# A change to a kernel

A Trainium2 kernel in raw Bass. Each change is traced through the code before it is run; then its result is given, and at the end why.

## The inputs

The reference program's inputs, by name, type and shape:

~~~text
L0_attn_x: float32 [8, 512, 128]
L0_attn_Wq: float32 [128, 128]
L0_attn_bq: float32 [128]
L0_attn_Wdown: float32 [128, 32]
L0_attn_bdown: float32 [32]
L0_attn_Wup: float32 [32, 256]
L0_attn_bup: float32 [256]
L0_attn_Wout: float32 [128, 128]
L0_attn_bout: float32 [128]
L0_ffn_ln1_weight: float32 [128]
L0_ffn_ln1_bias: float32 [128]
L0_ffn_ln2_weight: float32 [128]
L0_ffn_ln2_bias: float32 [128]
L0_ffn_qkv_weight: float32 [192, 128]
L0_ffn_proj_weight: float32 [128, 128]
L0_ffn_router_weight: float32 [128, 8]
L0_ffn_moe_w1: float32 [8, 128, 256]
L0_ffn_moe_w2: float32 [8, 256, 128]
~~~

## The kernel

This version passes the check below. Parts that the changes do not touch are left out, as marked.

~~~python
from contextlib import ExitStack
import numpy as np
import concourse.bass as bass
from concourse import mybir
F32 = mybir.dt.float32
BF16 = mybir.dt.bfloat16
U32 = mybir.dt.uint32
ALU = mybir.AluOpType
ACT = mybir.ActivationFunctionType
AX_X = mybir.AxisListType.X
P = 128
S, T, D = 8, 512, 128
TT = T // P
NT = S * TT
H, HD = 16, 8
LAT = 32
G, QH = 4, 4
GW = (QH + 2) * HD
QKV = G * GW
E, FF, TOPK = 8, 256, 2
FH = FF // P
CAP = int(np.ceil(S * T * TOPK / E * 1.25))
CT = CAP // P
SLOTS = E * CAP
HALVES = NT * E // P
EPS = 1e-5
# ... lines 27 to 44 stand in the diff
    slots_d = nc.dram_tensor("slot_rows", (SLOTS + S * T * TOPK, ROW), F32, kind="Internal").ap()
    expert_d = nc.dram_tensor("expert_rows", (SLOTS + TOPK * CAP, D), F32, kind="Internal").ap()
    with ExitStack() as ctx:
        def sb(name, shape, dt=F32):
            return ctx.enter_context(nc.sbuf_tensor(name, shape, dt))
        def ps(name, shape, dt=F32):
            return ctx.enter_context(nc.psum_tensor(name, shape, dt))
        def sem(name):
            return ctx.enter_context(nc.semaphore(name))
        def room(of, at, *shape):
            n = int(np.prod(shape))
            names = [f"a{k}" for k in range(len(shape))]
            return of[:, at:at + n].rearrange(f"p ({' '.join(names)}) -> p {' '.join(names)}", **dict(zip(names, shape)))
        first = dict(identf=identf, ln1w=ln1w, wqkv=wqkv, ln1b=ln1b, wrouter=wrouter, ln2w=ln2w)
        later = dict(wdown=wdown, bdown=bdown, wq=wq, bq=bq, wupk=wupk, wupv=wupv, wproj=wproj, ln2b=ln2b,
                     wout=wout, bout=bout.rearrange("(o d) -> o d", o=1), ones1=ones1, rev8=rev8, ebase=ebase, dump=dump, tri=tri, allones=allones, earlier=earlier)
        sizes = dict(identf=[P, P], ln1w=[P, 1], ln1b=[P, 1], wqkv=[P, QKV], wdown=[P, LAT], bdown=[LAT, 1], wq=[P, D], bq=[1, D],
# ... lines 62 to 68 stand in the diff
        m33 = sb("m33", [LAT + 1, P])
        eps = sb("eps", [P, 2])
        xn_all = sb("xn_all", [P, TT, S, D])
        rows_all = sb("rows_all", [P, TT * S * ROW])
        block_q = room(rows_all, 0, TT, G, S, QH * HD)
        block_kv = sb("block_kv", [P, TT, S, ZQ - D])
        z2x = room(rows_all, 0, TT, S, ROW)
        xr = room(rows_all, 0, S, TT, D)
        qkv_h = sb("qkv_h", [P, 3, S, TT * D])
        q_all, k_all, v_all = (qkv_h[:, i] for i in range(3))
        prod = sb("prod", [P, 6 * H * H * HD])
        prodA, prodB, prodC = (room(prod, i * 2 * H * H * HD, 2, H * H * HD) for i in range(3))
        zeros = room(prodC[:, 1, :], 0, 1, ROW)
        score = sb("score", [P, 2, TT * H * H])
        hmax = sb("hmax", [P, 2, TT * H])
        hsum = sb("hsum", [P, 2, TT * H])
        stat = sb("stat", [P, NT, 6])
        rows_of = "mean spread dev dev_z inv inv_z off off_z dif sq ratio mean2 dev2 inv2 off2".split()
# ... lines 87 to 94 stand in the diff
        less0, only0 = room(flat, 7168, P), room(flat, 7296, P)
        wqkv_s, router_s = room(flat, 7424, QKV), room(flat, 7616, E)
        spread2, spread2b, wprojT = room(flat, 7680, P), room(flat, 7808, P), room(flat, 7936, P)
        rlog = room(flat, 8064, NT, E)
        rtmp = room(flat, 8320, NT, E)
        xe = room(flat, 0, 2, CT, ROW)
        xeT = room(flat, 2 * CT * ROW, CAP)
        hT = room(flat, 2 * CT * ROW + CAP, FH, CAP)
        ye = room(flat, 2 * CT * ROW + 3 * CAP, 2, CT, D)
        w1_sb = room(flat, 2 * CT * ROW + 5 * CAP, 2, FF)
        w2_sb = room(flat, 2 * CT * ROW + 5 * CAP + 2 * FF, 2, FH, D)
        yg = room(flat, 0, S, TT, TOPK, D)
        aoT = sb("aoT", [P, T])
        prodB_C = room(prod, 2 * H * H * HD, 4, H * H * HD)
        value_buf = [prodB_C[:, a, :] for a in range(TT)]
        UNIT = S * (S + 1) // 2 * QH * HD
        def from_key(kind, par, t):
            at = (t * S - t * (t - 1) // 2) * QH * HD
            return room(prod, (2 * kind + par) * 2 * UNIT, 2, UNIT)[:, :, at:at + (S - t) * QH * HD]
# ... lines 114 to 117 left out
        logit = sb("logit", [P, NT, E])
        best = sb("best", [P, TOPK, NT])
        onehot = room(flat, 2048, TOPK, NT, E)
        place = room(flat, 2560, NT, E)
        kept = room(flat, 2816, NT, E)
        placed = room(flat, 3072, TOPK, NT, E)
        tmp1 = sb("tmp1", [P, NT])
        slot = sb("slot", [P, TOPK, NT])
        other = sb("other", [P, TOPK, NT])
        gate = sb("gate", [P, TOPK, NT])
        ebase1 = sb("ebase1", [P, E])
        gate_e, to_e, none_e = sb("gate_e", [P, 2, CT]), sb("to_e", [P, 2, CT]), sb("none_e", [P, 2, CT])
        to_at = sb("to_at", [P, 2, CT], U32)
        tot16 = sb("tot16", [P, NT * E], BF16)
        mask16 = sb("mask16", [P, NT, E], BF16)
        scatter_at = sb("scatter_at", [P, TOPK, NT], U32)
        banks = ps("banks", [P, 8 * T])
        bank = [banks[:, i * T:(i + 1) * T] for i in range(8)]
        smax = bank[VALUE_BANK][:, S * G * HD:S * G * HD + 2 * S * QH].rearrange("p (l m) -> p l m", l=2)
        names = """first_in consts_in filled folds_made scaled_made wz_ready wz_kept lat_ready lat_kept wx_ready wx_kept
            router_made turned_w_kept router_ready router_kept wpx_kept
            moments spread_done dev_done off_done zb_done zb_part xn_done turned turn_kept piece_ready piece_kept ratio_done
# ... lines 140 to 146 stand in the diff
        x_in = [sem(f"x_in{i}") for i in range(TT)]
        w_in, ye_out, y_out = ([sem(f"{n}{i}") for i in range(2)] for n in ("w_in", "ye_out", "y_out"))
        moe_in = [sem(f"moe_in{i}") for i in range(S)]
        xe_in = [sem(f"xe_in{i}") for i in range(2 * 3)]
        block = ctx.enter_context(nc.Block())
        def wait_past(eng, name, count):
            if count > 0:
                eng.wait_ge(W[name] if isinstance(name, str) else name, count)
        n_first, n_consts = 16 * len(first), 16 * len(later)
# ... lines 156 to 158 left out
        def mrow(name, h, end=None):
            return mom[:, rows_of.index(name), h * S:(end or h + 1) * S]
        def turn_of(kind, h, g):
            k = TURNS.index((kind, h, g))
            return k + 1, bank[k % 2]
        def piece_of(kind, i, j):
# ... lines 165 to 173 stand in the diff
            return block_kv[:, h, t, 2 * par * 2 * HD:2 * (par + 1) * 2 * HD].rearrange("p (l w) -> p l w", l=2)[:, :, 0:HD]
        def block_value(h, par, t):
# ... lines 176 to 191 stand in the diff
                                         v.rearrange("p (g d) -> p g d", g=H).unsqueeze(1).broadcast_to([P, H, H, HD]), ALU.mult)
            return eng.tensor_tensor(value_buf[a].rearrange("p (h d g) -> p h d g", g=H, h=H),
                                     p.unsqueeze(2).broadcast_to([P, H, HD, H]),
                                     v.rearrange("p (d g) -> p d g", g=H).unsqueeze(1).broadcast_to([P, H, HD, H]), ALU.mult)
        @block.sync
        def _(sp):
            def load_x(h):
                sp.dma_start(xn_all[:, h], x.rearrange("s (a p) d -> p a s d", p=P)[:, h]).then_inc(x_in[h], 16)
            load_x(0)
            for n, src in first.items():
                sp.dma_start(C[n][:], src).then_inc(W["first_in"], 16)
            for h in range(1, TT):
                load_x(h)
            for n, src in later.items():
                sp.dma_start(C[n][:], src).then_inc(W["consts_in"], 16)
            sp.wait_ge(W["zero_done"], 1)
            for k in range(CT):
                sp.dma_start(slots_d[k * E * P:(k + 1) * E * P, :].rearrange("(p a) d -> p a d", p=P),
                             zeros.broadcast_to([P, E, ROW])).then_inc(W["zero_out"], 16)
            for s in range(S):
                sp.dma_start(expert_d[1 + s * E * P:1 + (s + 1) * E * P, :].rearrange("(p a) d -> p a d", p=P),
                             zeros[:, :, 0:D].broadcast_to([P, E, D])).then_inc(W["zero_rows"], 16)
            def load_weights(e):
                sp.dma_start(w1_sb[:, e % 2], w1[e]).then_inc(w_in[e % 2], 16)
                sp.dma_start(w2_sb[:, e % 2], w2[e].rearrange("(f p) d -> p f d", p=P)).then_inc(w_in[e % 2], 16)
            def load_rows(e):
                for q, (at, n) in enumerate(chunks):
                    sp.dma_start(xe[:, e % 2, at // P:(at + n) // P], slots_d[e * CAP + at:e * CAP + at + n, :]
                                 .rearrange("(a p) d -> p a d", p=P)).then_inc(xe_in[3 * (e % 2) + q], 16)
            load_weights(0)
# ... lines 222 to 228 stand in the diff
            for e in range(E - 2):
                sp.wait_ge(W["part_kept"], PARTS * e + 3)
                sp.wait_ge(W["told"], e + 1)
                load_rows(e + 2)
                sp.wait_ge(W["part_ready"], PARTS * (e + 1))
                load_weights(e + 2)
            for par in range(2):
                sp.wait_ge(ye_out[par], 16 * CT * (E // 2))
            for s in range(S):
                sp.dma_start(yg[:, s].rearrange("p a k d -> p a (k d)"),
                             expert_d[1 + s * T * TOPK:1 + (s + 1) * T * TOPK, :].rearrange("(a p k) d -> p a (k d)", p=P, k=TOPK)).then_inc(moe_in[s], 16)
            for s in range(S):
                if s < POOL_GATES:
                    sp.wait_ge(W["pool_res"], s + 1)
                else:
                    sp.wait_ge(W["res_done"], s - POOL_GATES + 1)
                sp.dma_start(out[s].rearrange("(a p) d -> p a d", p=P), xr[:, s]).then_inc(y_out[s % 2], 16)
            for par in range(2):
                sp.wait_ge(y_out[par], 16 * (S // 2))
        @block.vector
        def _(dve):
# ... lines 250 to 252 left out
            V.memset(eps[:, 1:2], EPS * EPS)
            V.memset(zb[:, :, :, 0:1], 1.0)
            V.memset(m33[LAT:LAT + 1], 0.0).then_inc(W["filled"], 1)
            V.memset(only0, 0.0)
# ... lines 257 to 263 stand in the diff
                dve.wait_ge(W[name], count[name])
            def rows_seen(h):
                for s in range(S):
                    i = V.bn_stats(stat[:, h * S + s, :], xn_all[:, h, s, :])
                i.then_inc(W["moments"], 1)
                count["moments"] += 1
            def spreads(h, end, mean, dev, done):
                J = slice(h * S, end * S)
                dve.wait_ge(W["moments"], count["moments"])
# ... lines 273 to 275 left out
                link("moments", V.tensor_tensor(sq, stat[:, J, 2], stat[:, J, 5], ALU.add))
                V.tensor_scalar(mean, mean, 0.5, None, ALU.mult)
                link("moments", V.tensor_tensor(dif, dif, dif, ALU.mult))
                V.scalar_tensor_tensor(dev, dif, float(D // 4), sq, ALU.mult, ALU.add).then_inc(W[done], 1)
            def scales(h, end, nth):
                dve.wait_ge(W["dev_done"], nth)
                at = rows_of.index("inv")
                J = slice(h * S, end * S)
                link("moments", V.reciprocal(mom[:, at:at + 2, J], mom[:, at - 2:at, J]))
# ... lines 285 to 299 left out
            def fold():
                dve.wait_ge(W["first_in"], n_first)
                V.tensor_scalar(keep[:], C["identf"][:, 0:1], -1.0, 1.0, ALU.mult, ALU.add)
                V.tensor_copy(only0[:, 0:1], C["ln1b"][:])
                V.tensor_scalar(less0, C["identf"][:], C["identf"][:, 0:1], None, ALU.subtract).then_inc(W["folds_made"], 1)
# ... lines 305 to 318 left out
            def scores_of_unit(u):
                par = u % 2
                wait_past(dve, "s_diff", u)
                wait_past(dve, "pv_prod", u - 1)
                for t in reversed(range(S)):
# ... lines 324 to 330 left out
                V.tensor_tensor(sc2[par], sc, smax.unsqueeze(3).broadcast_to([P, 2, S * QH, S]), ALU.subtract).then_inc(W["s_diff"], 1)
            def values_of_unit(u):
                h, par = u // 2, u % 2
                dve.wait_ge(W["s_exp"], u + 1)
                wait_past(dve, "unit_kept", u - 1)
# ... lines 336 to 343 left out
                i.then_inc(W["pv_prod"], 1)
                dve.wait_ge(W["s_sum"], u + 1)
                V.reciprocal(ssum[par], ssum[par]).then_inc(W["s_rsum"], 1)
            def keep_unit(u):
# ... lines 348 to 352 left out
                for l in range(2):
                    at = (2 * par + l) * QH * HD
# ... lines 355 to 357 left out
                i.then_inc(W["unit_kept"], 1)
# ... lines 359 to 362 left out
            def residual(h):
                dve.wait_ge(W["piece_kept"], piece_of("qkv", h, 0)[0])
                J = slice(h * S, (h + 1) * S)
                V.tensor_tensor(rlog[:, J], block_kv[:, h, :, QKV - D:], mrow("ratio", h).unsqueeze(2).broadcast_to([P, S, E]), ALU.mult).then_inc(W["row_of_logits"], 1)
# ... lines 367 to 370 left out
                i.then_inc(W["h1_done"], 1)
# ... lines 372 to 375 left out
                i.then_inc(W["proj_read"], 1)
                dve.wait_ge(W["h1_done"], h + 1)
# ... lines 378 to 380 left out
            def centred(h, end):
                J = slice(h * S, end * S)
                dve.wait_ge(W["router_kept"], 1)
                dve.wait_ge(W["proj_read"], end)
                step(V.tensor_tensor(rtmp[:, J], wide(mrow("mean2", h, end)), each(router[:, 0:E], (end - h) * S), ALU.mult))
                step(V.tensor_tensor(rtmp[:, J], rlog[:, J], rtmp[:, J], ALU.subtract))
            def choices(h, end, nth):
                J, n = slice(h * S, end * S), (end - h) * S
# ... lines 389 to 395 left out
                for k in range(TOPK):
# ... lines 397 to 400 left out
                    step(V.tensor_tensor(t8, t8, each(C["rev8"][:], n), ALU.mult))
# ... lines 402 to 419 left out
            V.tensor_scalar(ebase1[:], C["ebase"][:], 1.0, None, ALU.add)
# ... lines 421 to 426 left out
            dump = C["dump"][:].rearrange("p (k n) -> p k n", k=TOPK)
# ... lines 428 to 448 left out
            step(V.tensor_tensor(flat_ne(placed), flat_ne(onehot), kept.rearrange("p n e -> p (n e)").unsqueeze(1).broadcast_to([P, TOPK, NT * E]), ALU.mult))
            step(V.tensor_reduce(slot[:], placed, AX_X, ALU.add))
            step(V.tensor_scalar(other[:], slot[:], 0.0, None, ALU.is_equal))
            step(V.scalar_tensor_tensor(placed[:, 0, 0:TOPK * NT // E].rearrange("p n e -> p (n e)").rearrange("p (k n) -> p k n", k=TOPK), dump, 1.0, other[:], ALU.add, ALU.mult))
            behind = placed[:, 0, 0:TOPK * NT // E].rearrange("p n e -> p (n e)").rearrange("p (k n) -> p k n", k=TOPK)
            V.scalar_tensor_tensor(scatter_at[:], slot[:], -1.0, behind, ALU.add, ALU.add).then_inc(W["index_done"], 1)
# ... lines 455 to 465 stand in the diff
                src = rows(score[:, s % 2])
                own(V.tensor_reduce(hmax[:, s % 2], src, AX_X, ALU.max))
                V.tensor_tensor(src, src, hmax[:, s % 2].unsqueeze(2).broadcast_to([P, TT * H, H]), ALU.subtract).then_inc(W["row_diff"], 1)
            def totals(s):
                dve.wait_ge(W["row_exp"], s + 1)
# ... lines 471 to 483 stand in the diff
                    dve.wait_ge(W["pv_summed"], 2 * PE_PV.index(s) + 2)
                    src = bank[HEAD_BANK]
                else:
                    src = k_all[:, s]
                V.tensor_tensor(k_all[:, s].rearrange("p (m d) -> p m d", d=HD), src.rearrange("p (m d) -> p m d", d=HD),
                                hsum[:, s % 2].unsqueeze(2).broadcast_to([P, TT * H, HD]), ALU.mult).then_inc(W["ao_done"], 1)
            def gated(s):
                dve.wait_ge(W["silu_done"], s + 1)
                dve.wait_ge(W["attn_done"], s + 1)
                V.tensor_tensor(v_all[:, s, :], v_all[:, s, :], q_all[:, s, :], ALU.mult).then_inc(W["gate_done"], 1)
                dve.wait_ge(W["gate_done"], s - POOL_GATES + 1)
                dve.wait_ge(W["tail_in"], 16)
                V.tensor_tensor(xr[:, s], xr[:, s], v_all[:, s, :].rearrange("p (a d) -> p a d", a=TT), ALU.add).then_inc(W["res_done"], 1)
# ... lines 497 to 500 left out
            for s in range(S):
# ... lines 502 to 505 left out
                if s - 1 in PE_PV:
# ... lines 507 to 510 left out
                if s not in PE_PV:
                    normalize(s)
            for s in range(POOL_GATES, S):
                gated(s)
        @block.tensor
        def _(pe):
            M = nc.tensor
            def turn(kind, h, g, src):
                k, dst = turn_of(kind, h, g)
                wait_past(pe, "turn_kept", k - 2)
                for a in range(TT):
                    i = M.transpose(dst[:, a * P:(a + 1) * P], src[:, g * TT + a, :], C["identf"][:])
# ... lines 523 to 527 left out
            M.matmul(bank[5][:, 0:QKV], less0, wqkv_s, start=True, stop=False)
            M.matmul(bank[5][:, 0:QKV], only0, C["wqkv"][:], start=False, stop=True)
            M.matmul(bank[5][:, QKV:ZQ], less0, router_s, start=True, stop=True).then_inc(W["wz_ready"], 1)
# ... lines 531 to 535 left out
            def project_rows(h, pieces):
                for j in pieces:
                    k, dst = piece_of("qkv", h, j)
                    pe.wait_ge(W["turn_kept"], turn_of("z", h, j // 2)[0])
                    wait_past(pe, "piece_kept", bank_free(k - 1))
                    for i in range(2):
                        m = M.matmul(dst[:, i * ZQ:(i + 1) * ZQ], zT[:, h % 2, (2 * j + i) * P:(2 * j + i + 1) * P], wz[:], start=True, stop=True)
                    m.then_inc(W["piece_ready"], 1)
# ... lines 544 to 551 left out
            M.matmul(bank[5][0:LAT, 0:D], C["wdown"][:], less0, start=True, stop=True)
            M.transpose(bank[5][:, D:2 * D], C["wproj"][:], C["identf"][:]).then_inc(W["lat_ready"], 1)
            M.matmul(bank[6][:, 0:D], less0, C["wq"][:], start=True, stop=False)
            M.matmul(bank[6][:, 0:D], C["identf"][0:1, :], C["bq"][:], start=False, stop=True)
            pe.wait_ge(W["lat_kept"], 1)
            M.matmul(bank[6][:, D:2 * D], m33[:], C["wupk"][:], start=True, stop=True)
            M.matmul(bank[6][:, 2 * D:3 * D], m33[:], C["wupv"][:], start=True, stop=True).then_inc(W["wx_ready"], 1)
            pe.wait_ge(W["router_made"], 1)
            M.matmul(bank[7][:, 0:E], spread2, C["wrouter"][:], start=True, stop=True)
            M.matmul(bank[7][:, E:2 * E], spread2b, C["wrouter"][:], start=True, stop=True)
            pe.wait_ge(W["turned_w_kept"], 1)
            M.matmul(bank[7][:, 2 * E:3 * E], wprojT, router_s, start=True, stop=True).then_inc(W["router_ready"], 1)
# ... lines 564 to 567 left out
            def value_sums(u):
                par = u % 2
                pe.wait_ge(W["piece_kept"], S)
                pe.wait_ge(W["pv_prod"], u + 1)
                wait_past(pe, "unit_kept", u)
                total = bank[SUM_BANK].rearrange("p (l m d) -> p l m d", l=2, d=HD)
                for t in range(S):
                    i = M.matmul(total[:, :, t * QH:, :], C["identf"][:], from_key(1, par, t).rearrange("p l (m d) -> p l m d", d=HD),
                                 start=(t == 0), stop=(t == S - 1))
                i.then_inc(W["pv_ready"], 1)
            def turn_block(h):
                pe.wait_ge(W["unit_kept"], 2 * h + 2)
                for g in range(2):
                    turn("b", h, g, block_out[:, h % 2])
            def project_block(h):
                if h == 0:
                    pe.wait_ge(W["wpx_kept"], 1)
                    pe.wait_ge(W["wx_kept"], 1)
                wait_past(pe, "proj_read", h)
                wait_past(pe, "h1_done", h)
                for b, lo, hi in PROJ_GROUPS:
                    pe.wait_ge(W["turn_kept"], turn_of("b", h, 0 if hi <= TT else 1)[0])
# ... lines 590 to 604 stand in the diff
            turn_normed(0)
            turn_twice_normed(3)
            turn_block(0)
            value_sums(2)
            project_block(0)
# ... lines 610 to 617 left out
            value_sums(5)
            turn_normed(3)
            turn_block(2)
            value_sums(6)
            project_block(2)
# ... lines 623 to 628 stand in the diff
            for h in range(HALVES):
                i = M.matmul(bank[1][:, h * P:(h + 1) * P], mask[:, h * P:(h + 1) * P], C["allones"][:], start=True, stop=True)
            i.then_inc(W["tot_ready"], 1)
            M.matmul(bank[0][:, 0:NT * E], C["tri"][:], mask, start=True, stop=False)
            pe.wait_ge(W["tot_kept"], 1)
            for h in range(HALVES):
                i = M.matmul(bank[0][:, 0:NT * E], tot16[:, h * P:(h + 1) * P], C["earlier"][:, h * NT * E:(h + 1) * NT * E],
                             start=False, stop=(h == HALVES - 1))
            i.then_inc(W["pos_ready"], 1)
            def expert(e):
                par = e % 2
                def free(k):
                    if PARTS * e + k >= BANKS:
                        pe.wait_ge(W["part_kept"], PARTS * e + k - BANKS + 1)
                    return bank[k % BANKS]
                for q in range(3):
                    dst = free(q)
                    pe.wait_ge(xe_in[3 * par + q], 16 * (e // 2 + 1))
                    for a in range(4 * q, min(4 * q + 4, CT)):
                        i = M.transpose(dst[:, (a % 4) * P:(a % 4 + 1) * P], xe[:, par, a, 2:2 + D], C["identf"][:])
                    i.then_inc(W["part_ready"], 1)
                pe.wait_ge(w_in[par], 32 * (e // 2 + 1))
                for f in range(FH):
                    for m, (at, n) in enumerate(chunks):
                        dst = free(3 + 3 * f + m)
                        pe.wait_ge(W["part_kept"], PARTS * e + m + 1)
                        M.matmul(dst[:, 0:n], w1_sb[:, par, f * P:(f + 1) * P], xeT[:, at:at + n],
                                 start=True, stop=True).then_inc(W["part_ready"], 1)
                for q in range(3):
                    dst = free(3 + 3 * FH + q)
                    pe.wait_ge(W["part_kept"], PARTS * e + 3 + 3 * (FH - 1) + q + 1)
                    for a in range(4 * q, min(4 * q + 4, CT)):
                        for f in range(FH):
                            i = M.matmul(dst[:, (a % 4) * P:(a % 4 + 1) * P], hT[:, f, a * P:(a + 1) * P],
                                         w2_sb[:, par, f, :], start=(f == 0), stop=(f == FH - 1))
                    i.then_inc(W["part_ready"], 1)
            def sum_values(s, p):
                n = PE_PV.index(s)
                pe.wait_ge(W["pv_made"], 2 * n + p + 1)
                wait_past(pe, "ao_done", PE_PV[n - 1] + 1 if n else 0)
                for g in range(H):
                    i = M.matmul(bank[HEAD_BANK][:, 2 * p * D:2 * (p + 1) * D].rearrange("p (a h d) -> p a h d", a=2, h=H), C["identf"][:],
                                 prodB_C[:, 2 * p:2 * p + 2].rearrange("p a (h g d) -> p g a h d", g=H, h=H)[:, g], start=(g == 0), stop=(g == H - 1))
                i.then_inc(W["pv_summed"], 1)
            def attention_out(s):
                pe.wait_ge(W["ao_done"], s + 1)
                wait_past(pe, "attn_done", s)
                for a in range(TT):
                    i = M.transpose(bank[OUT_BANK][:, a * P:(a + 1) * P], k_all[:, s, a * D:(a + 1) * D], C["identf"][:])
                i.then_inc(W["ao_ready"], 1)
                pe.wait_ge(W["aoT_done"], s + 1)
                M.matmul(bank[OUT_BANK].rearrange("p (a d) -> p a d", a=TT), C["ones1"][:], C["bout"][:].unsqueeze(1).broadcast_to([1, TT, D]), start=True, stop=False)
                for a in range(TT):
                    i = M.matmul(bank[OUT_BANK][:, a * D:(a + 1) * D], aoT[:, a * P:(a + 1) * P], C["wout"][:], start=False, stop=(a == TT - 1))
                i.then_inc(W["attn_ready"], 1)
            def tail_sum(s):
                wait_past(pe, "silu_done", s - BANKS + 1)
                dst = bank[s % BANKS].rearrange("p (a d) -> p a d", a=TT)
                M.matmul(dst, C["identf"][:], xn_all[:, :, s, :], start=True, stop=False)
                pe.wait_ge(moe_in[s], 16)
# ... lines 689 to 720 stand in the diff
            for s in range(POOL_GATES, S):
                tail_sum(s)
        @block.scalar
        def _(act):
            A = nc.scalar
# ... lines 726 to 738 left out
            def keep_turned(kind, h, g, dst):
                k, src = turn_of(kind, h, g)
                act.wait_ge(W["turned"], k)
                A.copy(dst[:, g * T:(g + 1) * T], src[:]).then_inc(W["turn_kept"], 1)
            def keep_z(h):
                if h >= 2:
                    act.wait_ge(W["piece_ready"], piece_of("qkv", h - 2, 0)[0])
                for g in range(2):
                    keep_turned("z", h, g, zT[:, h % 2])
            def keep_qkv(h, pieces):
                for j in pieces:
                    k, src = piece_of("qkv", h, j)
                    act.wait_ge(W["piece_ready"], k)
                    two = src[:, 0:2 * ZQ].rearrange("p (a c) -> p a c", a=2)
                    A.copy(block_q[:, h, :, 2 * j:2 * j + 2, :].rearrange("p g a c -> p a g c"), two[:, :, 0:D].rearrange("p a (g c) -> p a g c", g=G))
                    A.copy(block_kv[:, h, 2 * j:2 * j + 2, :], two[:, :, D:]).then_inc(W["piece_kept"], 1)
            def keep_normed(h):
                for g in range(2):
                    k, src = turn_of("x", h, g)
                    act.wait_ge(W["turned"], k)
                    A.activation(v_all[:, g * TT:(g + 1) * TT, h * D:(h + 1) * D], src[:].rearrange("p (s d) -> p s d", s=TT), ACT.Identity,
                                 bias=C["identf"][:, 0:1], scale=keep[:]).then_inc(W["turn_kept"], 1)
            def keep_block(h):
# ... lines 762 to 779 stand in the diff
                A.copy(bank[VALUE_BANK][:, 0:S * G * HD].rearrange("p (s g d) -> p s g d", s=S, g=G),
                       block_kv[:, h, :, 0:QKV - D].rearrange("p s (g w) -> p s g w", g=G)[:, :, :, HD:]).then_inc(W["v_placed"], 1)
            def exponentials_of_unit(u):
                act.wait_ge(W["s_diff"], u + 1)
# ... lines 784 to 800 left out
            A.activation(wqkv_s, C["wqkv"][:], ACT.Copy, scale=C["ln1w"][:])
            A.activation(router_s, C["wrouter"][:], ACT.Copy, scale=C["ln2w"][:]).then_inc(W["scaled_made"], 1)
            twice_normed(0)
            act.wait_ge(W["wz_ready"], 1)
            A.copy(wz[:, 0:D].rearrange("p (g c) -> p g c", g=G), bank[5][:, 0:QKV].rearrange("p (g c) -> p g c", g=G)[:, :, 0:QH * HD])
            A.copy(wz[:, D:QKV].rearrange("p (g c) -> p g c", g=G), bank[5][:, 0:QKV].rearrange("p (g c) -> p g c", g=G)[:, :, QH * HD:])
            A.copy(wz[:, QKV:], bank[5][:, QKV:ZQ]).then_inc(W["wz_kept"], 1)
# ... lines 808 to 823 left out
            A.copy(m33[0:LAT, 1:], bank[5][0:LAT, 1:D])
            A.copy(m33[0:LAT, 0:1], C["bdown"][:]).then_inc(W["lat_kept"], 1)
            A.activation(spread2, C["identf"][:], ACT.Identity, bias=C["ln2w"][:], scale=0.0)
            A.activation(spread2b, C["identf"][:], ACT.Identity, bias=C["ln2b"][:], scale=0.0).then_inc(W["router_made"], 1)
            A.copy(wprojT, bank[5][:, D:2 * D]).then_inc(W["turned_w_kept"], 1)
# ... lines 829 to 836 stand in the diff
            A.copy(wpx[:, D:], bank[7][:, 2 * E:3 * E]).then_inc(W["wpx_kept"], 1)
            exponentials_of_unit(2)
            keep_qkv(2, (1, 0))
            place_values(1)
# ... lines 841 to 859 left out
            exponentials_of_unit(7)
            keep_block(2)
            second_roots(0, TT - 1, 1)
            keep_block(TT - 1)
# ... lines 864 to 869 stand in the diff
            A.activation(gate[:, 1, :], tmp1[:], ACT.Exp).then_inc(W["route_exp"], 1)
            def exponentials(s):
                act.wait_ge(W["row_diff"], s + 1)
                A.activation(score[:, s % 2, :], score[:, s % 2, :], ACT.Exp, scale=SCALE).then_inc(W["row_exp"], 1)
            def expert(e):
                par = e % 2
                wait_past(act, "part_ready", PARTS * e)
                for m, (at, n) in enumerate(chunks):
                    act.wait_ge(W["part_ready"], PARTS * e + m + 1)
                    A.activation(xeT[:, at:at + n], bank[m % BANKS][:, 0:n], ACT.Identity, bias=C["ln2b"][:], scale=C["ln2w"][:]).then_inc(W["part_kept"], 1)
                for f in range(FH):
                    for m, (at, n) in enumerate(chunks):
                        k = 3 + 3 * f + m
                        act.wait_ge(W["part_ready"], PARTS * e + k + 1)
                        A.activation(hT[:, f, at:at + n], bank[k % BANKS][:, 0:n], ACT.Gelu_apprx_tanh).then_inc(W["part_kept"], 1)
                act.wait_ge(W["gate_known"], e + 1)
                wait_past(act, ye_out[par], 16 * CT * (e // 2))
                for q in range(3):
                    k = 3 + 3 * FH + q
                    act.wait_ge(W["part_ready"], PARTS * e + k + 1)
                    for a in range(4 * q, min(4 * q + 4, CT)):
                        i = A.activation(ye[:, par, a, :], bank[k % BANKS][:, (a % 4) * D:(a % 4 + 1) * D], ACT.Copy, scale=gate_e[:, par, a:a + 1])
                    i.then_inc(W["part_kept"], 1)
            def keep_attention(s):
                act.wait_ge(W["ao_ready"], s + 1)
                wait_past(act, "attn_ready", s)
                A.copy(aoT[:], bank[OUT_BANK]).then_inc(W["aoT_done"], 1)
                act.wait_ge(W["attn_ready"], s + 1)
                A.copy(q_all[:, s, :], bank[OUT_BANK]).then_inc(W["attn_done"], 1)
            def gates(s):
# ... lines 900 to 914 stand in the diff
            for e in range(E):
                expert(e)
                if e in OUT_AFTER:
# ... lines 918 to 929 stand in the diff
            for s in range(POOL_GATES, S):
                gates(s)
        @block.gpsimd
        def _(pool):
            Q = nc.gpsimd
            def key_products(u):
# ... lines 936 to 938 left out
                for t in reversed(range(S)):
                    pool.wait_ge(W["piece_kept"], piece_of("qkv", h, t // 2)[0])
                    Q.tensor_tensor(from_key(0, par, t).rearrange("p l (m d) -> p l m d", d=HD), q[:, :, t * QH:],
                                    block_key(h, par, t).unsqueeze(2).broadcast_to([P, 2, (S - t) * QH, HD]), ALU.mult).then_inc(W["qk_prod"], 1)
# ... lines 943 to 953 left out
            def read_slots(e):
# ... lines 955 to 964 left out
                Q.tensor_tensor(none_e[:, par], none_e[:, par], C["dump"][:, par * NT:par * NT + CT], ALU.mult).then_inc(W["to_known"], 1)
# ... lines 966 to 979 left out
            for s in range(POOL_GATES):
                pool.wait_ge(W["silu_done"], s + 1)
                pool.wait_ge(W["attn_done"], s + 1)
                Q.tensor_tensor(v_all[:, s, :], v_all[:, s, :], q_all[:, s, :], ALU.mult).then_inc(W["pool_gate"], 1)
                pool.wait_ge(W["pool_gate"], s + 1)
                Q.tensor_tensor(xr[:, s], xr[:, s], v_all[:, s, :].rearrange("p (a d) -> p a d", a=TT), ALU.add).then_inc(W["pool_res"], 1)
def kernel(L0_attn_x, L0_attn_Wq, L0_attn_bq, L0_attn_Wdown, L0_attn_bdown, L0_attn_Wup, L0_attn_bup, L0_attn_Wout,
# ... lines 987 to 991 left out
    wup = np.concatenate([np.asarray(L0_attn_Wup), np.asarray(L0_attn_bup)[None]]).reshape(LAT + 1, H, 2, HD)
    col = lambda v: np.asarray(v).reshape(-1, 1)
    own = np.ascontiguousarray
    freq = (1.0 / 10000.0 ** (np.arange(0, HD, 2, dtype=np.float32) / np.float32(HD))).astype(np.float32)
    angle = (np.arange(T, dtype=np.float32)[:, None] * freq).reshape(TT, P, 1, 1, HD // 2).transpose(1, 0, 2, 3, 4)
    table = lambda first, second: own(np.broadcast_to(np.concatenate([first, second], 3), (P, TT, H, 2, HD // 2)), np.float32).reshape(P, TT * D)
    bf16 = ml_dtypes.bfloat16
    token = np.arange(NT)[None, None, :] * P + np.arange(P)[:, None, None]
    arrays = dict(
        x=np.asarray(L0_attn_x), wq=np.asarray(L0_attn_Wq), bq=np.asarray(L0_attn_bq)[None], wdown=np.asarray(L0_attn_Wdown),
        bdown=col(L0_attn_bdown), wupk=own(wup[:, :, 0].reshape(LAT + 1, D)), wupv=own(wup[:, :, 1].transpose(0, 2, 1)).reshape(LAT + 1, D),
# ... lines 1003 to 1008 left out
        earlier=own(np.kron(np.triu(np.ones((NT, NT), np.float32), 1), np.eye(E, dtype=np.float32))
                    .reshape(HALVES, P, NT * E).transpose(1, 0, 2)).reshape(P, -1).astype(bf16),
        tri=np.triu(np.ones((P, P), np.float32), 1).astype(bf16), allones=np.ones((P, P), bf16),
# ... lines 1012 to 1021 left out
~~~

## The check

Each version is built for the chip and then run in the instruction-level simulator with its race detector on. The run must end, and the outputs must be finite and agree with the reference within bounds. A version can fail by a data race, a semaphore race, a deadlock, NaN or inf, wrong values, a read of memory that it has not written, or a refusal by the build. The simulator fills memory that was never written with NaN and refuses most reads of bytes that still belong to an earlier tile.

## Change 1, to the kernel above

~~~diff
--- before.py
+++ after.py
@@ -27,18 +27,20 @@
 SCALE = float(1.0 / np.sqrt(np.float32(HD)))
 NEG = -3.0e38
 TURNS = [(kind, int(h), g) for kind, h in ("z0", "z1", "z2", "x0", "z3", "b0", "x1", "b1", "x2", "x3", "b2", "b3") for g in range(2)]
-PIECES = [("qkv", h, j) for h in range(TT) for j in reversed(range(S // 2))] + [("px", s, a) for s in range(S) for a in range(TT)]
+PIECES = [("qkv", h, j) for h in range(TT) for j in reversed(range(S // 2))]
 PIECE_BANK, VALUE_BANK, SUM_BANK = 2, 3, 4
 PROJ_GROUPS = [(5, 0, 3), (6, 3, 6), (7, 6, 8)]
 PQ = D + E
 ZQ = QKV + E
 PE_PV = [0, 1, 2]
-BANKS = 4
+Q_BANK = (2, 3, 2, 5, 3, 5, 3, 5)
+V_BANK = (4, 1, 4, 4, 6, 4, 6, 4)
+BANKS = 3
 HEAD_BANK, OUT_BANK = 6, 7
 ROW = D + 4
 FIRST, SECOND = slice(0, D + 2), slice(2, ROW)
-EXPONENTIAL_AFTER = {0: 3, 2: 4, 5: 5}
-OUT_AFTER = {0: 1, 1: 2, 4: 3, 6: 4}
+EXPONENTIAL_AFTER = {0: 3, 2: 4, 4: 5, 7: 6}
+OUT_AFTER = {0: 1, 2: 2, 3: 3, 5: 4}
 POOL_GATES = S - 2
 def build(nc, x, wq, bq, wdown, bdown, wupk, wupv, wout, bout, ln1w, ln1b, ln2w, ln2b,
           wqkv, wproj, wrouter, w1, w2, cos, sin, identf, ones1, tri, allones, rev8, ebase, dump, earlier, out):
@@ -62,7 +64,9 @@
                      wupk=[LAT + 1, D], wupv=[LAT + 1, D], wproj=[P, D],
                      ln2w=[P, 1], ln2b=[P, 1], wrouter=[P, E], wout=[P, D], bout=[1, D], ones1=[1, P], rev8=[P, E], ebase=[P, E],
                      dump=[P, TOPK * NT], tri=[P, P], allones=[P, P], earlier=[P, HALVES * NT * E])
-        C = {n: sb("c_" + n, sizes[n], BF16 if n in ("tri", "allones", "earlier") else F32) for n in [*first, *later]}
+        wx = sb("wx", [P, 4, D])
+        parts = dict(wq=wx[:, 0, :], wupk=wx[0:LAT + 1, 1, :], wupv=wx[0:LAT + 1, 2, :], bq=wx[0:1, 3, :])
+        C = {n: parts[n] if n in parts else sb("c_" + n, sizes[n], BF16 if n in ("tri", "allones", "earlier") else F32) for n in [*first, *later]}
         wz = sb("wz", [P, ZQ])
         keep = sb("keep", [P, 1])
         router = sb("router", [P, 2 * E])
@@ -87,8 +91,7 @@
         mom = sb("mom", [P, len(rows_of), NT])
         flat = sb("flat", [P, 8 * CAP])
         zb = room(flat, 0, 2, S, D)
-        wx = room(flat, 0, 4, D)
-        wpx = room(flat, 512, PQ)
+        wpx = room(flat, 10064, PQ)
         zT = room(flat, 2048, 2, S * P)
         bT = room(flat, 4096, S * P)
         block_out = room(flat, 5120, 2, S, D)
@@ -140,7 +143,7 @@
             qk_prod qk_score s_max s_diff s_exp s_sum s_rsum v_placed pv_prod pv_ready unit_kept
             proj_ready h1_done proj_read spread2_done dev2_done off2_done z2_done row_of_logits
             route diff_done route_exp mask_done tot_ready tot_kept pos_ready index_done zero_done zero_out zero_rows scattered
-            own row_diff row_exp pv_made pv_summed ao_done ao_ready aoT_done attn_ready attn_done
+            q_ready q_read k_ready k_kept v_ready v_read own row_diff row_exp pv_made pv_summed ao_done ao_ready aoT_done attn_ready attn_done
             part_ready part_kept told gate_known to_known
             tail_in tail_sum silu_done gate_done res_done pool_gate pool_res""".split()
         W = {n: sem(n) for n in names}
@@ -165,9 +168,7 @@
             k = PIECES.index((kind, i, j))
             return k + 1, bank[piece_bank(k)]
         def piece_bank(k):
-            if k < S:
-                return (PIECE_BANK, SUM_BANK)[k % 2]
-            return PIECE_BANK + (k % 2 if k >= PIECES.index(("px", 2, 0)) else 0)
+            return (PIECE_BANK, SUM_BANK)[k % 2]
         def bank_free(k):
             return max([i + 1 for i in range(k) if piece_bank(i) == piece_bank(k)], default=0)
         def block_key(h, par, t):
@@ -176,16 +177,14 @@
             return block_kv[:, h, t, 2 * par * 2 * HD:2 * (par + 1) * 2 * HD].rearrange("p (l w) -> p l w", l=2)[:, :, HD:]
         def head_outside(s):
             return s in PE_PV
-        def columns(s):
-            return (1, False) if head_outside(s) else (0, True)
         def qk_product(eng, dst, s, a):
             at = slice(a * D, (a + 1) * D)
             return eng.tensor_tensor(dst.rearrange("p (h g d) -> p h g d", h=H, g=H),
-                                     q_all[:, s, at].rearrange("p (h d) -> p h d", d=HD).unsqueeze(2).broadcast_to([P, H, H, HD]),
+                                     bank[Q_BANK[s]][:, at].rearrange("p (h d) -> p h d", d=HD).unsqueeze(2).broadcast_to([P, H, H, HD]),
                                      k_all[:, s, at].rearrange("p (g d) -> p g d", d=HD).unsqueeze(1).broadcast_to([P, H, H, HD]), ALU.mult)
         def pv_product(eng, s, a):
             p = score[:, s % 2, a * H * H:(a + 1) * H * H].rearrange("p (h g) -> p h g", g=H)
-            v = v_all[:, s, a * D:(a + 1) * D]
+            v = bank[V_BANK[s]][:, a * D:(a + 1) * D]
             if head_outside(s):
                 return eng.tensor_tensor(value_buf[a].rearrange("p (h g d) -> p h g d", g=H, h=H),
                                          p.unsqueeze(3).broadcast_to([P, H, H, HD]),
@@ -222,7 +221,6 @@
             load_weights(1)
             sp.wait_ge(W["index_done"], 1)
             sp.wait_ge(W["scattered"], 16 * NT * TOPK)
-            sp.wait_ge(W["piece_ready"], len(PIECES))
             load_rows(0)
             load_rows(1)
             sp.dma_start(xr, x.rearrange("s (a p) d -> p (s a) d", p=P).rearrange("p (s a) d -> p s a d", a=TT)).then_inc(W["tail_in"], 16)
@@ -257,7 +255,7 @@
             dve.wait_ge(W["filled"], 1)
             V.memset(m33[LAT:LAT + 1, 0:1], 1.0)
             V.memset(sc, NEG).then_inc(W["filled"], 1)
-            count = {"moments": 0, "route": 0, "own": 0}
+            count = {"moments": 0, "route": 0, "own": 0, "q_read": 0, "v_read": 0}
             def link(name, ins):
                 ins.then_inc(W[name], 1)
                 count[name] += 1
@@ -455,11 +453,12 @@
             def own(ins):
                 link("own", ins)
             def pairs(s, p):
-                dve.wait_ge(W["piece_kept"], piece_of("px", s, 2 * p + 1)[0])
+                dve.wait_ge(W["q_ready"], s + 1)
+                dve.wait_ge(W["k_kept"], s + 1)
                 wait_past(dve, "own", count["own"])
                 for i in range(2):
                     m = qk_product(V, prodA[:, i, :], s, 2 * p + i)
-                own(m)
+                link("q_read", m)
                 own(V.tensor_reduce(score[:, s % 2, 2 * p * H * H:2 * (p + 1) * H * H], prodA.rearrange("p l (m d) -> p (l m) d", d=HD), AX_X, ALU.add))
             rows = lambda v: v.rearrange("p (m g) -> p m g", g=H)
             def differences(s):
@@ -471,13 +470,14 @@
                 own(V.tensor_reduce(hsum[:, s % 2], rows(score[:, s % 2]), AX_X, ALU.add))
                 own(V.reciprocal(hsum[:, s % 2], hsum[:, s % 2]))
             def values(s, p):
+                dve.wait_ge(W["v_ready"], s + 1)
                 wait_past(dve, "pv_summed", max([2 * n + p + 1 for n, i in enumerate(PE_PV) if i < s], default=0))
                 for a in (2 * p, 2 * p + 1):
                     m = pv_product(V, s, a)
                 if s in PE_PV:
                     m.then_inc(W["pv_made"], 1)
                     return
-                own(m)
+                link("v_read", m)
                 own(V.tensor_reduce(k_all[:, s, 2 * p * D:2 * (p + 1) * D], prodB_C[:, 2 * p:2 * p + 2].rearrange("p l (m g) -> p (l m) g", g=H), AX_X, ALU.add))
             def normalize(s):
                 if s in PE_PV:
@@ -590,15 +590,48 @@
                     for s in range(lo, hi):
                         i = M.matmul(bank[b][:, (s - lo) * PQ:(s - lo + 1) * PQ], bT[:, s * P:(s + 1) * P], wpx, start=True, stop=True)
                     i.then_inc(W["proj_ready"], 1)
-            def project_heads(s):
+            def project_heads(s, dst, block):
                 pe.wait_ge(W["wx_kept"], 1)
                 pe.wait_ge(W["turn_kept"], turn_of("x", TT - 1, s // TT)[0])
                 for a in range(TT):
-                    k, dst = piece_of("px", s, a)
-                    wait_past(pe, "piece_kept", bank_free(k - 1))
-                    first = columns(s)[0]
-                    M.matmul(dst[:, 0:3 * D], v_all[:, s, a * D:(a + 1) * D], wx[:, first:first + 3, :].rearrange("p b d -> p (b d)"),
-                             start=True, stop=True).then_inc(W["piece_ready"], 1)
+                    i = M.matmul(dst[:, a * D:(a + 1) * D], v_all[:, s, a * D:(a + 1) * D], wx[:, block, :], start=True, stop=True)
+                return i
+            def project_q(s):
+                earlier = [i for i in range(s) if Q_BANK[i] == Q_BANK[s]]
+                if earlier:
+                    pe.wait_ge(W["q_read"], 2 * earlier[-1] + 2)
+                elif Q_BANK[s] == PIECE_BANK:
+                    pe.wait_ge(W["piece_kept"], len(PIECES))
+                elif Q_BANK[s] == VALUE_BANK:
+                    pe.wait_ge(W["s_diff"], 2 * TT)
+                    pe.wait_ge(W["pv_prod"], 2 * TT)
+                else:
+                    pe.wait_ge(W["h1_done"], TT)
+                    pe.wait_ge(W["proj_read"], TT)
+                project_heads(s, bank[Q_BANK[s]], 0).then_inc(W["q_ready"], 1)
+            def project_k(s):
+                if s == 0:
+                    pe.wait_ge(W["h1_done"], TT)
+                    pe.wait_ge(W["proj_read"], TT)
+                wait_past(pe, "k_kept", s)
+                project_heads(s, bank[OUT_BANK], 1).then_inc(W["k_ready"], 1)
+            def v_read(s):
+                if s in PE_PV:
+                    pe.wait_ge(W["pv_made"], 2 * PE_PV.index(s) + 2)
+                else:
+                    pe.wait_ge(W["v_read"], 2 * [i for i in range(S) if i not in PE_PV].index(s) + 2)
+            def project_v(s):
+                earlier = [i for i in range(s) if V_BANK[i] == V_BANK[s]]
+                if earlier:
+                    v_read(earlier[-1])
+                elif V_BANK[s] == SUM_BANK:
+                    pe.wait_ge(W["unit_kept"], 2 * TT)
+                    pe.wait_ge(W["piece_kept"], len(PIECES))
+                elif V_BANK[s] == HEAD_BANK:
+                    pe.wait_ge(W["ao_done"], PE_PV[2] + 1)
+                else:
+                    pe.wait_ge(W["tot_kept"], 1)
+                project_heads(s, bank[V_BANK[s]], 3 if head_outside(s) else 2).then_inc(W["v_ready"], 1)
             value_sums(0)
             project_rows(2, (1, 0))
             value_sums(1)
@@ -623,6 +656,10 @@
             value_sums(7)
             turn_block(3)
             project_block(3)
+            project_q(0)
+            project_v(0)
+            project_q(1)
+            project_k(0)
             pe.wait_ge(W["mask_done"], 2)
             pe.wait_ge(W["turn_kept"], len(TURNS))
             mask = mask16[:].rearrange("p n e -> p (n e)")
@@ -689,32 +726,45 @@
                 for k in range(TOPK):
                     i = M.matmul(dst, C["identf"][:], yg[:, s, :, k, :], start=False, stop=(k == TOPK - 1))
                 i.then_inc(W["tail_sum"], 1)
-            pe.wait_ge(W["h1_done"], TT)
-            pe.wait_ge(W["proj_read"], TT)
-            pe.wait_ge(W["unit_kept"], 2 * TT)
-            for s in range(S):
-                project_heads(s)
+            project_v(1)
+            for s in range(1, S):
+                project_k(s)
+            project_q(2)
+            project_q(3)
             sum_values(0, 0)
             sum_values(0, 1)
+            project_v(2)
+            project_q(4)
+            pe.wait_ge(W["k_kept"], S)
             attention_out(0)
             sum_values(1, 0)
             sum_values(1, 1)
             pe.wait_ge(W["index_done"], 1)
-            pe.wait_ge(W["piece_kept"], len(PIECES))
+            pe.wait_ge(W["q_read"], 2 * 3)
             for e in range(E):
                 expert(e)
+                if e == 0:
+                    sum_values(2, 0)
+                    project_v(3)
+                    sum_values(2, 1)
                 if e in OUT_AFTER:
                     attention_out(OUT_AFTER[e])
                 if e == 0:
-                    sum_values(2, 0)
-                    sum_values(2, 1)
+                    project_q(5)
+                if e == 1:
+                    project_v(4)
+                if e == 2:
+                    project_q(6)
+                    project_v(5)
+                if e == 4:
+                    project_q(7)
+                    project_v(6)
             pe.wait_ge(W["part_kept"], PARTS * E)
-            for s in range(4):
+            project_v(7)
+            for s in range(3):
                 tail_sum(s)
             attention_out(5)
-            for p in range(2 if 6 in PE_PV else 0):
-                sum_values(6, p)
-            for s in range(4, POOL_GATES):
+            for s in range(3, POOL_GATES):
                 tail_sum(s)
             attention_out(6)
             attention_out(7)
@@ -762,18 +812,9 @@
                 wait_past(act, "proj_ready", 3 * h)
                 for g in range(2):
                     keep_turned("b", h, g, bT)
-            def keep_heads(s):
-                for a in range(TT):
-                    k, src = piece_of("px", s, a)
-                    act.wait_ge(W["piece_ready"], k)
-                    at = slice(a * D, (a + 1) * D)
-                    three = src[:, 0:3 * D].rearrange("p (b d) -> p b d", d=D)
-                    if columns(s)[1]:
-                        A.copy(qkv_h[:, 0:2, s, at], three[:, 1:3])
-                        i = A.copy(qkv_h[:, 2, s, at], three[:, 0])
-                    else:
-                        i = A.copy(qkv_h[:, :, s, at], three)
-                    i.then_inc(W["piece_kept"], 1)
+            def keep_k(s):
+                act.wait_ge(W["k_ready"], s + 1)
+                A.copy(k_all[:, s, :], bank[OUT_BANK]).then_inc(W["k_kept"], 1)
             def place_values(h):
                 act.wait_ge(W["piece_kept"], piece_of("qkv", h, 0)[0])
                 wait_past(act, "pv_prod", 2 * h)
@@ -829,8 +870,7 @@
             A.copy(wpx[:, 0:D], C["wproj"][:])
             act.wait_ge(W["wx_ready"], 1)
             three = bank[6][:, 0:3 * D].rearrange("p (b d) -> p b d", d=D)
-            A.copy(wx[:, 1:3, :], three[:, 0:2])
-            A.copy(wx[:, 0, :], three[:, 2])
+            A.copy(wx[:, 0:3, :], three)
             A.copy(wx[:, 3, :].rearrange("p (g d) -> p g d", d=HD), three[:, 2].rearrange("p (d g) -> p g d", d=HD)).then_inc(W["wx_kept"], 1)
             act.wait_ge(W["router_ready"], 1)
             A.copy(router[:], bank[7][:, 0:2 * E]).then_inc(W["router_kept"], 1)
@@ -864,6 +904,7 @@
             rows_of_slots(0)
             rows_of_slots(1)
             second_roots(TT - 1, TT, 2)
+            keep_k(0)
             act.wait_ge(W["tot_ready"], 1)
             A.copy(tot16[:], bank[1][:, 0:NT * E]).then_inc(W["tot_kept"], 1)
             act.wait_ge(W["diff_done"], 1)
@@ -900,15 +941,13 @@
                 act.wait_ge(W["tail_sum"], s + 1)
                 act.wait_ge(W["ao_done"], s + 1)
                 A.activation(v_all[:, s, :], bank[s % BANKS], ACT.Silu).then_inc(W["silu_done"], 1)
-            keep_heads(0)
+            keep_k(1)
             rows_of_slots(2)
-            keep_heads(1)
+            keep_k(2)
             rows_of_slots(3)
-            keep_heads(2)
-            keep_heads(3)
+            for s in range(3, S):
+                keep_k(s)
             exponentials(0)
-            for s in range(4, S):
-                keep_heads(s)
             exponentials(1)
             keep_attention(0)
             exponentials(2)
@@ -918,12 +957,11 @@
                     keep_attention(OUT_AFTER[e])
                 if e in EXPONENTIAL_AFTER:
                     exponentials(EXPONENTIAL_AFTER[e])
-            exponentials(6)
-            for s in range(4):
+            for s in range(3):
                 gates(s)
             keep_attention(5)
             exponentials(7)
-            for s in range(4, POOL_GATES):
+            for s in range(3, POOL_GATES):
                 gates(s)
             keep_attention(6)
             keep_attention(7)
~~~

### Trace

1. Hunks in order.
 - Constants: `PIECES` loses its "px" entries. `Q_BANK` and `V_BANK` are new. `BANKS` goes from 4 to 3. `EXPONENTIAL_AFTER` and `OUT_AFTER` change.
 - Allocation: `wx` becomes its own SBUF tensor `[P,4,D]`, with `wq`, `wupk`, `wupv` and `bq` as parts of it. `wpx` moves to `flat` column 10064.
 - Semaphores: `q_ready q_read k_ready k_kept v_ready v_read` are added.
 - `piece_bank`: now `(PIECE_BANK, SUM_BANK)[k % 2]` for every k.
 - Products: q and v are read from PSUM banks.
 - SP: the wait on `piece_ready` is gone.
 - DVE: `pairs` and `values` wait and link on the new names.
 - PE: `project_q`, `project_k` and `project_v` replace the old projection, with new placements.
 - ACT: `keep_k` replaces `keep_heads`. The `wx` copies are reordered, and the gates loops split at 3.

2. Space in `flat`. CAP = ceil(8·512·2/8·1.25) = 1280, CT = 10, ROW = 132, so `flat` has 10240 columns. `w1_sb` starts at 2640+6400 = 9040 and ends at 9552. `w2_sb` holds 512 more and ends at 10064. `wpx` takes PQ = 136 columns, 10064 to 10200. It fits and meets no neighbour, even though `load_weights(0)` runs early.

3. Are the weight parts read before they are overwritten? The `later` loads fill `wx[:,0]`, `wx[0:33,1]`, `wx[0:33,2]` and `wx[0:1,3]`. PE reads them in the four bank 6 matmuls, the last of which increments `wx_ready`. ACT executes `act.wait_ge(W["wx_ready"], 1)` before `A.copy(wx[:, 0:3, :], three)`. Matmuls complete in program order, so all four reads are over by then. All four blocks are written on 128 partitions before `wx_kept`. Contents: 0 = q, 1 = k, 2 = v in (d g) order, 3 = v in (g d) order. `project_v` picks 3 when `head_outside`, else 2, which matches the two forms in `pv_product`.

4. Removed SP wait. It protected `wx` at `flat` 0..512 from `load_rows(0)`. `wx` has left `flat`, and `xe` covers 0..2640, which `wpx` no longer touches. `index_done` comes after `pos_ready`, hence after PE's earlier reads of `zT`. This closes.

5. Pieces. `PIECES` has 4·4 = 16 entries, in the order j = 3,2,1,0 for each h.
 - Before: k = 0..7 alternated banks 2 and 4. For k = 8..15 the index lay under `PIECES.index(("px", 2, 0))`, so the bank was 2.
 - After: k = 8..15 also alternate. k = 9 (h2,j2), 11 (h2,j0), 13 (h3,j2) and 15 (h3,j0) land in bank 4.
 - `SUM_BANK` is also 4, where `value_sums` accumulates. Do waits separate the two uses?

6. From sums to piece. `value_sums(0)` waits for `piece_kept` ≥ S = 8, `pv_prod` ≥ 1, and nothing on `unit_kept`, as `wait_past` skips 0. It fills all 512 columns of bank 4 and increments `pv_ready`. The next PE line is `project_rows(2, (1, 0))`.
 - For j=1, k = 10, bank 2.
 - For j=0, k = 11, bank 4. Its waits are `turn_kept` for ("z",2,0) and `wait_past(pe, "piece_kept", bank_free(k - 1))`, where the returned k is 12. So `bank_free(11)` gives 10, from index 9.
 - No wait names `unit_kept`. Both matmuls write columns 0..2·ZQ = 400 of bank 4 (ZQ = 192+8) with `start=True`.
 - The finished sums of unit 0 are consumed by DVE in `keep_unit`, whose reading lines are left out. Its printed increment is `i.then_inc(W["unit_kept"], 1)`, and the next `value_sums` waits for that count precisely to reuse the bank. Before that count PE may already write piece 11.

7. Could the ACT side order it by accident? `piece_kept` ≥ 10 concerns only pieces 0..9, and `turn_kept` concerns z2. Neither follows DVE's `unit_kept` 1 for unit 0, which cannot happen before `pv_ready` 1, just given. The PE matmul and the DVE read share bank 4 and nothing printed orders them. The Trainium skill's PSUM page says that a TensorE write and a VectorE read of one bank and quadrant at once raise a collision, and that nothing arbitrates.

8. From piece to sums. `value_sums(1)` waits for `piece_kept` ≥ 8, `pv_prod` ≥ 2 and `unit_kept` ≥ 1. Piece 11 needs `piece_kept` 12. ACT performs `keep_qkv(2, (1, 0))` only after `exponentials_of_unit(2)`, which needs `s_diff` 3. The `start=True` of `value_sums(1)` may thus overwrite piece 11 before ACT copies it. The wait of S = 8 was exact while only pieces 0..7 used bank 4; it now covers half of them. This is a second unordered pair on the same bank.

9. Does a later guard help? `project_v(0)` waits for `unit_kept` 8 and `piece_kept` 16, but only for its own use of bank 4. It runs long after pieces 11 and 15.

10. Remaining banks.
 - q(0) takes bank 2 after `piece_kept` 16. q(1) takes bank 3 after `s_diff` 8 and `pv_prod` 8. q(3) takes bank 5 after `h1_done` and `proj_read`.
 - v(1) takes bank 1 after `tot_kept`. Experts use banks 0, 1 and 2. Bank 1 is freed by `sum_values(1, 1)`, which waits for `pv_made` 4, and bank 2 by `q_read` ≥ 6.
 - v(4) takes bank 6 after `ao_done` 3, and v(6) after the `v_read` of s = 4.
 - k uses bank 7, paced by `k_kept`. `attention_out(0)` follows `k_kept` = 8.

11. Operands. `qk_product` reads one PSUM input and `k_all` from SBUF. `pv_product` reads `score` from SBUF and one bank. Each VectorE instruction has one PSUM tensor input, which is legal.

12. Progress. `project_q(7)` after expert 4 needs `q_read` 12, that is `pairs(5)`. `exponentials(4)` stands after expert 2 and feeds the values of s = 4. `project_v(6)` needs those values. No cycle appears in the printed lines, though part of the DVE loop is left out.

13. Weighing. Most new accesses have their own waits. The rewritten `piece_bank` puts pieces 9, 11, 13 and 15 into the bank of the unit sums, piece 11 without a wait in either direction. The pair is unordered on every schedule, so the race detector should meet it early, at piece 11 against unit 0's sums or a neighbouring pair, before any value is compared. Wrong values are second in rank. The forecast is a data race on PSUM bank 4.

Verdict before the run: it fails with a data race (chance of passing: 7 in 100).

### Result

The version failed with a data race.

~~~text
PsumBankConflict: PSUM bank conflict (core 0): DVE READ(banks) and the earlier PE WRITE(banks) both use PSUM bank 4, partitions 0-31, and nothing orders them: the earlier instruction is PE instruction #68 and engine DVE is only synchronized with PE instructions through #64.
Prior Instruction I-1245 :  PE Matmult out=[dt.float32@banks_set+2248:[[4096, 128], [1, 200]]] in=[dt.float32@wz_set:[[200, 128], [1, 200]], dt.float32@flat_set+2176:[[10240, 128], [1, 128]]] start_tensor_calc=True stop_tensor_calc=True tile_size=(128, 128) tile_position=(0, 0)  update:S[piece_ready]++1
Current Instruction I-381 : DVE TensorTensor wait:S[s_rsum]>=1 out=[dt.float32@flat_set+5120:[[10240, 128], [128, 8], [1, 32]]] in=[dt.float32@banks_set+2048:[[4096, 128], [1, 256]], dt.float32@hsum_set:[[128, 128], [1, 32], [0, 8]]] op=AluOpType.mult 
~~~

## Trying a fix

Step 6 found this fault. The PE write at column 2248 = 4·512 + 200 is piece 11's second matmul; the DVE read at 2048 takes unit 0's sums (`s_rsum` 1). `piece_bank` must keep every piece from index S on in bank 2, covering 9, 13 and 15 and step 8's reverse overwrite.

~~~diff
--- before.py
+++ after.py
@@ -169,5 +169,5 @@
             return k + 1, bank[piece_bank(k)]
         def piece_bank(k):
-            return (PIECE_BANK, SUM_BANK)[k % 2]
+            return (PIECE_BANK, SUM_BANK)[k % 2] if k < S else PIECE_BANK
         def bank_free(k):
             return max([i + 1 for i in range(k) if piece_bank(i) == piece_bank(k)], default=0)
~~~

Bank 4 then takes no piece after piece 7, and the waits for `piece_kept` S are exact again. `bank_free` follows the same function, so pieces 8 to 15 wait for one another in bank 2, as in the passing version. No count or space changes. The remaining risk is a second fault in the new projections, whose order against left-out DVE lines is not visible; the printed waits appear to close. Chance of passing: 83 in 100.

The patched version passed the check.

In that run the simulator's race detector found no unordered pair on bank 4, and the check met no second fault; it was not run on a chip. The patch cures the fault and gives up bank alternation for pieces 8 to 15. Waits on `unit_kept` in `project_rows` and on later pieces in `value_sums` were another possible place to mend; this was not tried, and whether such waits would all be met depends partly on left-out lines.

"No count or space changes" is false of counts: for the pieces from index 9 on, the count from `bank_free` rises by one, for piece 11 from 10 to 11. That the read takes unit 0's sums rests partly on left-out lines.

## Why change 1 failed

The rule is that a TensorE write must be ordered after the last read of what it overwrites, and must be ordered, one way or the other, against every access by another engine to the same PSUM bank and quadrant. Before the change, bank choice protected these lines: no piece after index 7 used bank 4, so `piece_kept` ≥ S covered every piece there.

The version could go wrong on a chip too. By the Trainium skill's PSUM page, such a collision is not arbitrated and can return wrong data; the sums may also be overwritten before they are read.

The trace in hindsight. The forecast was right. Steps 5 to 7 decided it and hold.

Step 13's "without a wait in either direction" is traced only for piece 11. The lines that place pieces 9, 13 and 15 among the unit sums, and the copies of those pieces, are left out. Step 4 takes the order of `index_done` after `pos_ready` from left-out lines, and step 12 admits that part of the DVE loop is missing.

The result settles the pair of steps 6 and 7. Step 8's second pair, `value_sums(1)` over the uncopied piece 11, was not reported, and the patched version does not have it. Its pass also supports steps 2, 3 and 10 to 12 in the simulator.

To carry over. When a simplified bank-choice function sends more pieces into a PSUM bank, list each new piece's index and bank, and check that its write is ordered after the last reader of every use of that bank that comes before it, not only of earlier pieces. Check that the uses that come after it are ordered after the copy of the new piece too.
